# A change to a kernel

A Trainium2 kernel in Tile for eight cores. Each change is traced through the code before it is run; then its result is given, and at the end why.

## The kernel

This version passes the check below. Parts that the changes do not touch are left out, as marked.

~~~python
import numpy as np
import ml_dtypes
import concourse.bass as bass
import concourse.tile as tile
from concourse import mybir
FP = mybir.dt.float32
BF = mybir.dt.bfloat16
HF = mybir.dt.float16
ACT = mybir.ActivationFunctionType
ALU = mybir.AluOpType
AX = mybir.AxisListType
B = 2
S = 256
D = 128
H = 8
HID = 341
CH = [(0, 114), (114, 114), (228, 113)]
NEG = -1.0e30
MESH = ("core_a", "core_b", "hbm")
def input_shard_spec():
    return {
        "L0_attn_embeddings": (MESH, None, None),
        "L0_c": (MESH, None),
    }
def _consts():
    cols = {}
    parts = []
    off = 0
    def add(name, a):
        nonlocal off
        a = np.asarray(a, np.float32)
        full = np.zeros((128, a.shape[1]), np.float32)
        full[: a.shape[0]] = a
        cols[name] = (off, a.shape[1])
        parts.append(full)
        off += a.shape[1]
# ... lines 37 to 53 left out
    e0 = off
    add("wp0", wp[:128])
    add("wp1", wp[128:])
    early = off
    add("blk", r[:, None] // 32 == r[None, :] // 32)
    for q in range(4):
        s_ = np.zeros((128, 128))
        s_[r % 32 == q] = 1
        add("selm%d" % q, s_)
    def ok(i, j):
        return (i >= j) & (i <= j + 64)
# ... lines 65 to 79 left out
    for nm, f in (("tq", np.sqrt(8.0) * sc), ("tk", np.sqrt(8.0) / sc)):
        add(nm, np.tile(np.concatenate([-s_ * f, c * f, s_ * f], 1), (4, 1)))
    add("cen", np.eye(128) - 1.0 / 128)
    add("avg", np.full((128, 128), 1.0 / 128))
    return np.concatenate(parts, 1).astype(np.float16), masks, cols, early, e0
class PB:
    def __init__(self, name, dt=FP):
        self.name, self.dt, self.t, self.left = name, dt, None, 0
LAT = {"PE": 0.2, "DVE": 0.13, "ACT": 0.14, "POOL": 0.16}
class Plan:
    def __init__(self):
        self.ops = []
        self.need = []
        self.avail = {}
    def __call__(self, eng, cost, fn, r=(), w=(), need=0):
        self.ops.append((eng, cost, fn, list(r), list(w)))
        self.need.append(need)
    def solve(self, nbank=8):
        ops = self.ops
        n = len(ops)
        preds = [dict() for _ in range(n)]
        writers, readers = {}, {}
        banks = [[] for _ in range(n)]
        uses = {}
        base = [0.0] * n
        def dep(i, j):
            if i != j:
                a, b = ops[j][0], ops[i][0]
                lat = 0.0 if a == b == "PE" else LAT[a]
                if a != "PE" and b == "PE":
                    lat -= 0.08
                preds[i][j] = max(lat, 0.0)
        for i, (eng, cost, fn, r, w) in enumerate(ops):
            for k in r:
                if k in self.avail:
                    base[i] = max(base[i], self.avail[k])
                for j in writers.get(k, ()):
                    dep(i, j)
                readers.setdefault(k, []).append(i)
            for k in w:
                if isinstance(k, PB):
                    if k not in writers:
                        banks[i].append(k)
                    for j in writers.get(k, ()):
                        dep(i, j)
                rd = readers.pop(k, [])
                for j in rd:
                    dep(i, j)
                if [j for j in rd if j != i]:
                    writers[k] = []
                writers.setdefault(k, []).append(i)
            for k in set(x for x in r + w if isinstance(x, PB)):
                uses[k] = uses.get(k, 0) + 1
        succ = [[] for _ in range(n)]
        for i in range(n):
            for j, l in preds[i].items():
                succ[j].append((i, l))
        prio = [0.0] * n
        for i in range(n - 1, -1, -1):
            prio[i] = ops[i][1] + max([l + prio[k] for k, l in succ[i]], default=0.0)
        left = dict(uses)
        free = [0.0] * nbank
        efree = {"PE": 0.0, "DVE": 0.0, "ACT": 0.0, "POOL": 0.0}
        npred = [len(p) for p in preds]
        rt = list(base)
        ready = {e: [i for i in range(n) if npred[i] == 0 and ops[i][0] == e] for e in efree}
        out = []
        fin = [0.0] * n
        while len(out) < n:
            best = None
            for e, lst in ready.items():
                cand = []
                for i in lst:
                    st = max(rt[i], efree[e])
                    nb = len(banks[i])
                    if nb:
                        nb = max(nb, self.need[i])
                        if len(free) < nb:
                            continue
                        st = max(st, sorted(free)[nb - 1])
                    cand.append((st, i))
                if not cand:
                    continue
                m = min(cand)[0]
                st, i = min(((st, i) for st, i in cand if st <= m + 0.02), key=lambda x: -prio[x[1]])
                if best is None or (st, -prio[i]) < (best[0], -prio[best[1]]):
                    best = (st, i)
            assert best is not None, "no bank order"
            st, i = best
            eng, cost, fn, r, w = ops[i]
            ready[eng].remove(i)
            free.sort()
            del free[: len(banks[i])]
            f = st + cost
            efree[eng] = f
            fin[i] = f
            out.append((st, i))
            for k in set(x for x in r + w if isinstance(x, PB)):
                left[k] -= 1
                if left[k] == 0:
                    free.append(f + 0.15)
            for k, l in succ[i]:
                rt[k] = max(rt[k], f + l)
                npred[k] -= 1
                if npred[k] == 0:
                    ready[ops[k][0]].append(k)
        self.makespan = max(fin)
        self.order = [i for st, i in sorted(out)]
        self.start = dict((i, st) for st, i in out)
        return self.order
def P_(cols):
    return cols / 1200.0
def V_(cols, rate=1.04, ptr=0):
    return 0.065 + cols * rate / 1000.0 + 0.06 * ptr
def A_(cols, psum=True, ptr=0):
    return (0.05 if psum else 0.093) + cols * 0.000833 + 0.093 * ptr
def kernel(tc: tile.TileContext, ins: dict, outs: list) -> None:
    nc = tc.nc
    pe, dve, act, pool = nc.tensor, nc.vector, nc.scalar, nc.gpsimd
    blob, masks, cols, early, e0 = _consts()
    table = nc.inline_tensor(blob, name="const_blob")
# ... lines 201 to 207 left out
    ):
        def SB(name, shape, dt):
            return wp.tile(list(shape), dt, name=name)
        x = SB("x", [128, 2, 2, D], BF)
        cst = SB("cst", [128, ncol], HF)
        cT = SB("cT", [128, 2], BF)
        wmod = SB("wmod", [128, 6, D], BF)
        G = SB("G", [64, D], BF)
# ... lines 216 to 224 left out
        def C(name):
            o, n = cols[name]
            return cst[:, o : o + n]
        nrow = 64 + 64 + 128 + 128 + 128 + 682
        rows = SB("rows", [1, 2, nrow], BF)
        o = 0
        ro = {}
        for nm, n in (("q_scale", 64), ("k_scale", 64), ("ln_g", 128), ("ln_b", 128), ("b2", 128), ("b1", 682)):
# ... lines 233 to 235 left out
        wqkv, wqk, wo, w1, w2 = [], [], [], [], []
# ... lines 237 to 260 left out
        def const(name, v, dt=FP, shape=(128, 1)):
            t = SB(name, shape, dt)
            dve.memset(t[:], v)
            return t
        onescol = const("onescol", 1.0, BF)
        ones = const("ones", 1.0, HF, (128, 128))
        eps = const("eps", 1e-5)
        tiny = const("tiny", 6e-20)
        ln256 = const("ln256", float(np.log(256.0)))
        one = const("one", 1.0, BF, (1, 1))
        xT = SB("xT", [128, 2, S], FP)
# ... lines 272 to 281 left out
        O = Plan()
        O.avail = {
            "x": 2.4, "c": 2.8, "wmod": 4.0, "cst0": 4.3, "G": 4.5, "cst1": 4.8, "rows": 8.5, "wqkv0": 6.0, "cst2": 8.2,
            "identb": 8.4, "msk": 8.9, "wo0": 9.6, "w10": 10.0, "w20": 10.6, "wqkv1": 12.0, "wo1": 12.5, "w11": 13.0, "w21": 13.5,
        }
        cpool = [0]
        def T(nm, shape=(128, 2), dt=FP):
            cpool[0] += 1
            return SB("%s_%d" % (nm, cpool[0]), shape, dt)
        def mm(out, l_, r_, start=True, stop=True, **kw):
            pe.matmul(out, l_, r_, start=start, stop=stop, **kw)
        th, den, om = T("th"), T("den"), T("om")
        scs = [T("sc", dt=BF) for _ in range(3)]
        O("ACT", A_(2, False), lambda: act.activation(th[:], cT[:], ACT.Exp, scale=-1.0), ["c"], ["th"])
        O("DVE", V_(2), lambda: dve.tensor_scalar(den[:], th[:], 1.0, None, ALU.add), ["th"], ["den"])
        O("DVE", V_(16), lambda: dve.reciprocal(den[:], den[:]), ["den"], ["den2"])
        O("DVE", V_(2), lambda: dve.tensor_mul(om[:], den[:], cT[:]), ["den2"], ["om0"])
        for q in range(3):
            O("DVE", V_(2), lambda q=q: dve.tensor_copy(scs[q][:], om[:]), ["om%d" % q], ["sc%d" % q])
            if q < 2:
                O("DVE", V_(2), lambda q=q: dve.tensor_sub(om[:], om[:], scs[q][:]), ["sc%d" % q], ["om%d" % (q + 1)])
        p_c = PB("p_c")
        for q in range(3):
            def f(q=q):
                for s in range(6):
                    mm(p_c.t[:, 2 * s : 2 * s + 2], wmod[:, s, :], scs[q][:], q == 0 and s == 0, q == 2, skip_group_check=True)
# ... lines 308 to 310 left out
        O("DVE", V_(12), lambda: dve.tensor_scalar(mod1[:], pcv(), 1.0, None, ALU.add), [p_c], ["mod1"])
        O("DVE", V_(12), lambda: dve.tensor_copy(modT[:], pcv()), [p_c], ["modT"])
        sgn, cgT, ca06 = T("sgn", (128, 2, 2)), T("cgT", (128, 2, 2)), T("ca06")
        O("DVE", V_(4), lambda: dve.tensor_scalar(sgn[:], modT[:, 2:6:3, :], 0.0, None, ALU.is_ge), ["modT"], ["sg0"])
        O("DVE", V_(4), lambda: dve.tensor_scalar(sgn[:], sgn[:], 2.0, -1.0, ALU.mult, ALU.add), ["sg0"], ["sg1"])
        O("DVE", V_(4), lambda: dve.tensor_mul(cgT[:], sgn[:], modT[:, 2:6:3, :]), ["sg1"], ["cg0"])
        O(
            "DVE", V_(4), lambda: dve.scalar_tensor_tensor(cgT[:], cgT[:], 0.25, sgn[:], ALU.max, ALU.mult), ["cg0"], ["cgT"],
        )
        O("DVE", V_(2), lambda: dve.tensor_scalar(ca06[:], mod1[:, 1, :], 0.6, None, ALU.mult), ["mod1"], ["ca06"])
        cg = T("cg", (128, 2, 2, D), HF)
        dgb = T("dgb", (128, 2, D), HF)
        for b in range(2):
            p_m = PB("p_m")
            for i in range(2):
# ... lines 326 to 328 left out
                    "DVE", V_(128, 0.26, 1), lambda dg=dg, src=src: dve.tensor_scalar(dg[:], ident, src, None, ALU.mult),
                    ["cst0", "cgT" if i else "ca06"], [("dg", b, i)],
                )
                O(
                    "PE", P_(128), lambda p_m=p_m, i=i, dg=dg: mm(p_m.t[:, 128 * i : 128 * i + 128], ones[:], dg[:]),
                    [("dg", b, i)], [p_m],
                )
            O(
                "ACT", A_(256), lambda p_m=p_m, b=b: act.copy(
                    cg[:, b, :, :], p_m.t[:, :256].rearrange("p (i d) -> p i d", i=2)
                ), [p_m], [("cg", b)],
# ... lines 340 to 343 left out
        O("DVE", V_(1), lambda: dve.tensor_scalar(gss[:], gss[:], 1e-16, None, ALU.max), ["gss"], ["gss2"])
        O("ACT", A_(1, False), lambda: act.activation(gl[:], gss[:], ACT.Ln), ["gss2"], ["gl"])
        O("ACT", A_(1, False), lambda: act.activation(grs[:], gl[:], ACT.Exp, scale=-0.5), ["gl"], ["grs"])
        O("DVE", V_(128, 0.26, 1), lambda: dve.tensor_scalar(gn[:], G[:], grs[:], None, ALU.mult), ["grs"], ["gn"])
        p_g = PB("p_g", HF)
        O("PE", P_(64), lambda: pe.transpose(p_g.t[:, :64], gn[:], ident[0:64, 0:64]), ["gn", "cst0"], [p_g])
        O("ACT", A_(64), lambda: act.copy(gnT[:], p_g.t[:, :64]), [p_g], ["gnT"])
        O("POOL", 0.5, lambda: pool.tensor_scalar(G4[:, :D], G[:], 0.4, None, ALU.mult), ["G"], ["G4"])
        for l in range(2):
            for j in range(2):
                for g in range(2):
                    O(
                        "POOL", 0.34, lambda l=l, j=j, g=g: pool.tensor_copy(
                            wqk[l][:, j, g, :, :, :], wqkv[l][:, j, 4 * g : 4 * g + 4, :, :].rearrange("k h r e -> k r h e")
                        ), ["wqkv%d" % l], [("wqk", l, j)],
                    )
        p_v = PB("p_v")
        colT = T("colT", (128, 2, 8))
        rep = T("rep", (1, 2, 4, 4, 32), BF)
        b1c = T("b1c", (114, 2, 6))
        for l in range(2):
            for j, nm in ((0, "q_scale"), (2, "k_scale")):
                for hf in range(2):
                    rr = rows[:, l, ro[nm] + 32 * hf : ro[nm] + 32 * hf + 32]
                    O(
                        "POOL", 0.23, lambda l=l, j=j, hf=hf, rr=rr: pool.tensor_copy(
                            rep[:, l, j + hf, :, :], rr[:, None, :].broadcast_to([1, 4, 32])
                        ), ["rows"], ["rep"],
                    )
        def f():
            first = True
            for l in range(2):
                for j in range(4):
                    mm(p_v.t[:, l * 8 + j : l * 8 + j + 1], rep[:, l, j, :, :], one[:], first, True, skip_group_check=True)
                    first = False
                for j, nm in ((4, "ln_g"), (5, "ln_b"), (6, "b2")):
                    mm(
                        p_v.t[:, l * 8 + j : l * 8 + j + 1], rows[:, l, ro[nm] : ro[nm] + 128], one[:], False, True,
                        skip_group_check=True,
                    )
                for hf in range(2):
                    for c, (c0, cn) in enumerate(CH):
                        f0 = ro["b1"] + hf * HID + c0
                        oo = 16 + l * 6 + hf * 3 + c
                        mm(p_v.t[:cn, oo : oo + 1], rows[:, l, f0 : f0 + cn], one[:], False, True, skip_group_check=True)
        O("PE", 1.7, f, ["rep", "rows"], [p_v])
        def f():
            act.copy(colT[:, :, 0:7], p_v.t[:, :16].rearrange("p (l c) -> p l c", l=2)[:, :, 0:7])
            pb = p_v.t[:, 16:28].rearrange("p (l h c) -> p l h c", l=2, h=2)
            bv = b1c.rearrange("p l (h c) -> p l h c", h=2)
            act.copy(bv[:, :, :, 0:2], pb[:114, :, :, 0:2])
            act.copy(bv[:113, :, :, 2:3], pb[:113, :, :, 2:3])
        O("ACT", 0.2, f, [p_v], ["colT"])
        tabs = [T("tab", (128, 2, 2, 512), HF) for l in range(2)]
        for l in range(2):
            for j, nm in ((1, "tk"), (0, "tq")):
                for hf in range(2):
                    src = C(nm)[:, 256:768] if hf == 0 else C(nm)[:, 0:512]
                    O(
                        "DVE", V_(512, 0.26, 1), lambda l=l, j=j, hf=hf, src=src: dve.tensor_scalar(
                            tabs[l][:, j, hf, :], src, colT[:, l, 2 * j + hf : 2 * j + hf + 1], None, ALU.mult
                        ), ["cst2", "colT"], [("tab", l, j, hf)],
                    )
        xn = T("xn", (128, 2, 2, D), HF)
        z = T("z", (128, 2, 2, D + 1), HF)
        e = T("e", (128, 2, 2, 64), HF)
        eb = T("eb", (128, 2, 2, 64), HF)
        x1 = T("x1", (128, 2, 2, D))
        hn = T("hn", (128, 2, 2, D), HF)
        def layernorm(src, dst, b, tg, keys, bcols):
            st_, mv, t, rs = T("bst", (128, 2, 6)), T("bmv", (128, 2, 2)), T("brl"), T("brs")
            for i in range(2):
                O("DVE", 0.2, lambda i=i: dve.bn_stats(st_[:, i, :], src[:, b, i, :]), keys(i), [(tg, "st", b, i)])
                O("DVE", 0.07, lambda i=i: dve.bn_aggr(mv[:, i, :], st_[:, i, :]), [(tg, "st", b, i)], [(tg, "mv", b)])
            O("ACT", 0.19, lambda: act.activation(t[:], mv[:, :, 1], ACT.Ln, bias=eps[:, 0:1]), [(tg, "mv", b)], [(tg, "l", b)])
            O("ACT", 0.1, lambda: act.activation(rs[:], t[:], ACT.Exp, scale=-0.5), [(tg, "l", b)], [(tg, "rs", b)])
            for i in range(2):
                O(
                    "DVE", bcols, lambda i=i: dve.tensor_scalar(
                        dst[:, b, i, :], src[:, b, i, :], mv[:, i, 0:1], rs[:, i : i + 1], ALU.subtract, ALU.mult
                    ), [(tg, "rs", b), (tg, "mv", b)], [(tg, "n", b, i)],
                )
        def front(b):
            layernorm(x, xn, b, "x", lambda i: ["x"], 0.22)
            xk = [("x", "n", b, 0), ("x", "n", b, 1)]
            p_d, p_dm, p_t = PB("p_d"), PB("p_dm"), PB("p_t")
            d = [C("d0"), C("d1")]
            def f():
                for i in range(2):
                    mm(p_d.t[:, :256], xn[:, b, i, :], d[i], i == 0, i == 1)
            O("PE", P_(512), f, xk + ["cst0"], [p_d])
            sqd, difT = T("sqd", (128, S), BF), T("difT", (128, S), HF)
            m1 = mod1[:, 1, b : b + 1]
            O("ACT", A_(256, True, 1), lambda: act.activation(sqd[:], p_d.t[:, :256], ACT.Square, scale=m1), [p_d, "mod1"], [("sqd", b)])
            O("DVE", V_(256, 1.04, 1), lambda: dve.tensor_scalar(difT[:], p_d.t[:, :256], m1, None, ALU.mult), [p_d, "mod1"], [("difT", b)])
            def f():
                for t in range(2):
                    ts = slice(t * 128, t * 128 + 128)
                    mm(p_dm.t[:, 128 + t : 129 + t], sqd[:, ts], onescol[:])
            O("PE", 0.06, f, [("sqd", b)], [p_dm])
            def f():
                for t in range(2):
                    ts = slice(t * 128, t * 128 + 128)
                    mm(p_dm.t[:, t * 64 : t * 64 + 64], difT[:, ts], gnT[:])
            O("PE", 0.11, f, [("difT", b), "gnT"], [p_dm])
            def f():
                for t in range(2):
                    for i in range(2):
                        mm(p_t.t[:, t * 128 : t * 128 + 128], d[i][:, t * 128 : t * 128 + 128], xn[:, b, i, :], i == 0, i == 1)
# ... lines 453 to 456 left out
            K = lambda *n: [(k, b) for k in n]
            O("DVE", V_(2), lambda: dve.tensor_scalar(msafe[:], mag2(), 1e-18, None, ALU.max), [p_dm], K("msafe"))
            O("DVE", V_(2), lambda: dve.tensor_scalar(val[:], mag2(), 1e-12, None, ALU.is_gt), [p_dm], K("val"))
# ... lines 460 to 464 left out
                "DVE", V_(128), lambda: dve.tensor_reduce(
                    dm[:], p_dm.t[:, :128].rearrange("p (k g) -> p k g", k=2), AX.X, ALU.max, negate=True
                ), [p_dm], K("dm"),
            )
            O("DVE", V_(2), lambda: dve.scalar_tensor_tensor(inv2[:], inv[:], 2.0, val[:], ALU.mult, ALU.mult), K("inv", "val"), K("inv2"))
            O("DVE", V_(2), lambda: dve.tensor_mul(nb[:], dm[:], inv2[:]), K("dm", "inv2"), K("nb"))
# ... lines 471 to 477 left out
            O("DVE", V_(2), lambda: dve.tensor_scalar(t1[:], ex[:], 1.0, None, ALU.add), K("ex"), K("t1"))
            O("DVE", V_(16), lambda: dve.reciprocal(t1[:], t1[:]), K("t1"), K("t2"))
            O("DVE", V_(2), lambda: dve.tensor_scalar(mw[:], t1[:], 2.0, -1.0, ALU.mult, ALU.add), K("t2"), K("mw"))
            O("DVE", V_(2), lambda: dve.scalar_tensor_tensor(alpha[:], mw[:], 0.5, inv2[:], ALU.mult, ALU.mult), K("mw", "inv2"), K("alpha"))
            O("POOL", 0.12, lambda: pool.tensor_copy(z[:, b, :, D : D + 1], mw[:, :, None]), K("mw"), K("z"))
            for t in range(2):
                O(
                    "DVE", V_(128, 1.04, 1), lambda t=t: dve.scalar_tensor_tensor(
                        z[:, b, t, :D], p_t.t[:, t * 128 : t * 128 + 128], alpha[:, t : t + 1], cg[:, b, 0, :], ALU.mult, ALU.mult
                    ), [p_t] + K("alpha", "cg"), K("z"),
# ... lines 488 to 491 left out
                    "DVE", 0.2, lambda t=t: dve.tensor_scalar(
                        eb[:, b, t, :], e[:, b, t, :], esum[:, t : t + 1], mw[:, t : t + 1], ALU.mult, ALU.mult
                    ), K("es", "mw"), K("eb"),
# ... lines 495 to 497 left out
            def f():
                for i in range(2):
                    mm(p_u.t[:64, 0:256], eb[:, b, i, :], w[i], i == 0, i == 1)
            O("PE", P_(512), f, K("eb") + ["cst1"], [p_u])
            U = T("U", (64, 256), HF)
            O("ACT", A_(256), lambda: act.copy(U[:], p_u.t[:64, 0:256]), [p_u], K("U"))
            pv_ = lambda: p_o.t[:, :258].rearrange("p (t d) -> p t d", t=2)
            def f():
                for t in range(2):
                    for i in range(2):
                        mm(pv_()[:, t, :], w[i][:, t * 128 : t * 128 + 128], z[:, b, i, :], t == 0 and i == 0, False, skip_group_check=True)
            O("PE", P_(516), f, K("z") + ["cst1"], [p_o], need=2)
            def f():
                for t in range(2):
                    mm(pv_()[:, t, :], U[:, t * 128 : t * 128 + 128], G4[:], False, True, skip_group_check=True)
            O("PE", P_(258), f, K("U") + ["G4"], [p_o])
            ws, tr = T("ws"), T("tr", (128, 2, D))
            O("DVE", V_(2), lambda: dve.tensor_scalar(ws[:], pv_()[:, :, D], 1e-8, None, ALU.max), [p_o], K("ws"))
# ... lines 516 to 518 left out
                    "DVE", V_(128, 1.04, 1), lambda t=t: dve.scalar_tensor_tensor(
                        tr[:, t, :], pv_()[:, t, :D], ws[:, t : t + 1], cg[:, b, 1, :], ALU.mult, ALU.mult
                    ), [p_o] + K("ws2", "cg"), [("tr", b, t)],
                )
                O("DVE", V_(128), lambda t=t: dve.tensor_add(x1[:, b, t, :], tr[:, t, :], x[:, b, t, :]), [("tr", b, t)], [("x1", b, t)])
            layernorm(x1, hn, b, "y", lambda i: [("x1", b, i)], 0.28)
            p_h = PB("p_h", HF)
            for t in range(2):
                O("PE", P_(128), lambda t=t: pe.transpose(p_h.t[:, t * 128 : t * 128 + 128], hn[:, b, t, :], ident), [("y", "n", b, t)], [p_h])
            sc_, bi = mod1[:, 4, b : b + 1], modT[:, 3, b : b + 1]
            ph = lambda sl: p_h.t[sl, :256].rearrange("p (i t) -> p i t", i=2)
            O(
                "DVE", V_(256, 1.04, 2), lambda: dve.tensor_scalar(
                    xsh[0][:64, b, :].rearrange("p (t i) -> p i t", i=2), ph(slice(0, 64)), sc_[:64, :], bi[:64, :], ALU.mult, ALU.add
                ), [p_h], [("xs", 0, b)],
            )
            def f():
                pp_ = ph(slice(64, 128))
                act.activation(
                    xsh[0][64:128, b, 1:256:2], pp_[:, 0, :], ACT.Identity, scale=sc_[64:128, :], bias=bi[64:128, :]
                )
                act.activation(
                    xsh[0][64:128, b, 2:256:2], pp_[:, 1, :127], ACT.Identity, scale=sc_[64:128, :], bias=bi[64:128, :]
                )
            O("ACT", 0.68, f, [p_h], [("xs", 0, b)])
            O(
                "DVE", V_(256, 1.04, 2), lambda: dve.tensor_scalar(
                    xT[:, b, :].rearrange("p (t i) -> p i t", i=2), ph(slice(0, 128)), sc_, bi, ALU.mult, ALU.add
                ), [p_h], [("xT", b)],
            )
        idr = msk[:, 0:128].rearrange("p (a q) -> p a q", a=2)
        mr = msk[:, 128:640].rearrange("p (a t k) -> p a t k", a=2, t=2)
        rot_ = [T("rot", (128, 2, 2, 512), HF) for b in range(2)]
        sq_ = [[T("sq", (128, 2, 512), BF) for j in range(2)] for b in range(2)]
        lss_ = [[T("lss", (128, 512)) for j in range(2)] for b in range(2)]
        rb_ = [[T("rb", (128, 512)) for j in range(2)] for b in range(2)]
        X_ = [[T("X", (128, 2, 512), HF) for j in range(2)] for b in range(2)]
        mAB = [[[T("mAB", (128, 2, 2, 256), HF) for h in range(2)] for j in range(2)] for b in range(2)]
        P__ = [T("P", (128, 4, 512), HF) for b in range(2)]
        on_ = [T("on", (128, 2, H, 64), HF) for b in range(2)]
        oT_ = [T("oT", (128, 4, 256), HF) for b in range(2)]
        mT_ = [T("mT", (128, 128), BF) for b in range(2)]
        def attention(l, b):
            xk = ("xs", 2 * l, b)
            xs = xsh[2 * l][:, b, :]
            rot, P, on, oT, mT = rot_[b], P__[b], on_[b], oT_[b], mT_[b]
            setL = ["setL%d" % l]
            for j in (1, 0):
                sq, lss, rb, X = sq_[b][j], lss_[b][j], rb_[b][j], X_[b][j]
                px = [PB("p_qk") for _ in range(2)]
                for hf in range(2):
                    def f(hf=hf, j=j, px=px):
                        for g in range(2):
                            mm(px[hf].t[:, g * 256 : g * 256 + 256], wqk[l][:, j, g, hf, :, :], xs)
                    O("PE", P_(512), f, [xk, ("wqk", l, j)], [px[hf]], need=3 - hf)
                    O("ACT", A_(512), lambda hf=hf, sq=sq, px=px: act.activation(sq[:, hf, :], px[hf].t[:], ACT.Square), [px[hf]], [("sq", b, j, hf)])
                p_r = PB("p_r")
                for hf in range(2):
                    O(
                        "PE", P_(512), lambda hf=hf, sq=sq, p_r=p_r: mm(p_r.t[:], C("blk"), sq[:, hf, :], hf == 0, hf == 1),
                        [("sq", b, j, hf), "cst2"], [p_r],
                    )
                O(
                    "ACT", A_(512, True, 1), lambda lss=lss, p_r=p_r: act.activation(lss[:], p_r.t[:], ACT.Ln, scale=65536.0, bias=tiny[:, 0:1]),
                    [p_r] + setL, [("lss", b, j)],
                )
                O(
                    "ACT", A_(512, False, 1), lambda lss=lss, rb=rb: act.activation(rb[:], lss[:], ACT.Exp, scale=-0.5, bias=ln256[:, 0:1]),
                    [("lss", b, j)], [("rb", b, j)],
                )
                for hf in range(2):
                    O(
                        "DVE", V_(512), lambda hf=hf, X=X, rb=rb, px=px: dve.scalar_tensor_tensor(
                            X[:, hf, :], rb[:], 1e12, px[hf].t[:], ALU.min, ALU.mult
                        ), [px[hf], ("rb", b, j)], [("X", b, j, hf)],
                    )
                    def f(hf=hf, X=X, j=j):
                        xin = X[:, hf, :].rearrange("p (g t) -> p g t", g=2)
                        tb = tabs[l][:, j, hf, :].rearrange("p (r t) -> p r t", r=2)
                        dve.tensor_tensor(
                            mAB[b][j][hf][:], xin[:, None, :, :].broadcast_to([128, 2, 2, 256]),
                            tb[:, :, None, :].broadcast_to([128, 2, 2, 256]), ALU.mult,
                        )
                    O("DVE", V_(1024, 0.52), f, [("X", b, j, hf), ("tab", l, j, hf)], [("mAB", b, j)])
                O(
                    "DVE", V_(1024, 0.52), lambda j=j: dve.tensor_add(
# ... lines 605 to 607 left out
            for i, t0 in enumerate((0, 64, 128)):
                p = PB("p_v2")
                O("PE", P_(512), lambda p=p, t0=t0: mm(p.t[:], xs[:, t0 : t0 + 128], wqkv[l][:, 2, :, :, :]), [xk, "wqkv%d" % l], [p])
                O(
                    "ACT", A_(512), lambda p=p, i=i: act.copy(vaug[b][i][:, :, 0:64], p.t.rearrange("p (h d) -> p h d", h=H)),
                    [p], [("vaug", b, i)],
                )
            def rv(j, hh, r, g, t0, n):
                return rot[32 * hh : 32 * hh + 32, j, r, g * 256 + t0 : g * 256 + t0 + n]
            pss = [PB("p_s%d" % hh) for hh in range(4)]
            def f():
                for ab in range(2):
                    for par in range(2):
                        for hh in range(4):
                            hs = slice(32 * hh, 32 * hh + 32)
                            if par == 0:
                                rhs = mr[hs, ab, None, :, :].broadcast_to([32, 2, 2, 128])
                            else:
                                rhs = mr[hs, ab, 1, None, :].broadcast_to([32, 4, 128])
                            mm(
                                pss[hh].t[64 * par : 64 * par + 64, :], idr[hs, ab, :], rhs, ab == 0, False,
                                tile_position=(32 * hh, 64 * par), skip_group_check=True,
                            )
            O("PE", P_(1024) + 0.11, f, [("X", b, 0, 1), ("X", b, 1, 1), "msk"], pss)
            def f():
                for g in range(2):
                    for p_ in range(2):
                        for r in range(2):
                            for par in range(2):
                                for hh in range(4):
                                    k0 = 0 if p_ == 0 else 64 + 64 * par
                                    mm(
                                        pss[hh].t[64 * par : 64 * par + 64, g * 256 + p_ * 128 : g * 256 + p_ * 128 + 128],
                                        rv(0, hh, r, g, 128 * p_ + 64 * par, 64), rv(1, hh, r, g, k0, 128),
                                        False, r == 1, tile_position=(32 * hh, 64 * par), skip_group_check=True,
                                    )
            O("PE", P_(1024) + 0.11, f, [("rot", b, 0), ("rot", b, 1)], pss)
            for hh in range(4):
                O(
                    "DVE", V_(512), lambda hh=hh: dve.tensor_reduce(
                        mt_in[b][:, 32 * hh : 32 * hh + 4], pss[hh].t.rearrange("p (k n) -> p k n", k=4), AX.X, ALU.max, negate=True
                    ), [pss[hh]], [("mt", b)],
                )
            p_mt = PB("p_mt", BF)
            O("PE", P_(128), lambda: pe.transpose(p_mt.t[:, :128], mt_in[b][:], identb[:]), [("mt", b), "identb"], [p_mt, ("pmt", b)])
            O("DVE", V_(128, 0.52), lambda: dve.tensor_copy(mT[:], p_mt.t[:, :128]), [p_mt], [("mT", b)])
            pst = [PB("p_st%d" % hh) for hh in range(4)]
            def f():
                for ab in range(2):
                    for typ in (1, 0):
                        for hh in range(4):
                            hs = slice(32 * hh, 32 * hh + 32)
                            ov = pst[hh].t.rearrange("p (g w q) -> p g w q", g=2, w=4)
                            w0, nw = (1, 3) if typ else (0, 1)
                            mm(
                                ov[:, :, w0 : w0 + nw, :], mr[hs, ab, typ, :],
                                idr[hs, ab, None, None, :].broadcast_to([32, 2, nw, 64]),
                                ab == 0 and typ == 1, False, tile_position=(32 * hh, 0), skip_group_check=True,
                            )
                for g in range(2):
                    for q0, n, k0 in ((0, 128, 0), (128, 64, 64), (192, 64, 128)):
                        for r in range(2):
                            for hh in range(4):
                                mm(
                                    pst[hh].t[:, g * 256 + q0 : g * 256 + q0 + n], rv(1, hh, r, g, k0, 128), rv(0, hh, r, g, q0, n),
                                    False, False, tile_position=(32 * hh, 0), skip_group_check=True,
                                )
            O("PE", P_(2048) + 0.11, f, [("rot", b, 0), ("rot", b, 1), ("pmt", b)], pst)
            def f():
                for g in range(2):
                    for p_ in range(2):
                        for hh in range(4):
                            hs = slice(32 * hh, 32 * hh + 32)
                            mm(
                                pst[hh].t[:, g * 256 + p_ * 128 : g * 256 + p_ * 128 + 128],
                                C("selm%d" % (2 * g + p_))[hs, :], mT[hs, :],
                                False, True, tile_position=(32 * hh, 0), skip_group_check=True,
                            )
            O("PE", P_(512) + 0.11, f, [("mT", b)], pst)
            for hh in range(4):
                O("ACT", A_(512), lambda hh=hh: act.activation(P[:, hh, :], pst[hh].t[:], ACT.Exp), [pst[hh]], [("P", b)])
            vk = [("vaug", b, i) for i in range(3)]
            for p_ in range(2):
                for g in range(2):
                    p_o = PB("p_o2")
                    def f(p_=p_, g=g, p_o=p_o):
                        for hh in range(4):
                            for par in range(2):
                                ki = 0 if p_ == 0 else 1 + par
                                q0 = g * 256 + 128 * p_ + 64 * par
                                mm(
                                    p_o.t[64 * par : 64 * par + 64, hh * 65 : hh * 65 + 65],
                                    P[:, hh, q0 : q0 + 64], vaug[b][ki][:, 4 * g + hh, :], tile_position=(0, 64 * par),
                                )
# ... lines 702 to 705 left out
                    O(
                        "DVE", V_(256), lambda pv=pv, rd=rd, p_=p_, g=g: dve.tensor_tensor(
                            on[:, p_, 4 * g : 4 * g + 4, :], pv()[:, :, :64], rd[:, :, None].broadcast_to([128, 4, 64]), ALU.mult
                        ), [p_o, ("rd", b, p_, g)], [("on", b, p_, g)],
                    )
            for p_ in range(2):
                p_t = PB("p_ot", HF)
                for g in range(2):
                    def f(p_=p_, p_t=p_t, g=g):
                        for c in range(2 * g, 2 * g + 2):
                            pe.transpose(p_t.t[:, c * 128 : c * 128 + 128], on[:, p_, 2 * c : 2 * c + 2, :], ident)
                    O("PE", P_(256), f, [("on", b, p_, g)], [p_t])
                O(
                    "ACT", A_(512), lambda p_=p_, p_t=p_t: act.copy(
                        oT[:, :, 128 * p_ : 128 * p_ + 128], p_t.t[:, :512].rearrange("p (c t) -> p c t", c=4)
                    ), [p_t], [("oT", b, p_)],
                )
            p_y = PB("p_y")
            for p_ in range(2):
                def f(p_=p_):
                    for c in range(4):
                        ts = slice(128 * p_, 128 * p_ + 128)
                        mm(p_y.t[:, ts], wo[l][:, c, :], oT[:, c, ts], c == 0, c == 3)
                O("PE", P_(512), f, [("oT", b, p_), "wo%d" % l], [p_y])
            dst = xsh[2 * l + 1]
            kd = ("xs", 2 * l + 1, b)
            O("DVE", V_(256), lambda: dve.tensor_add(dst[:64, b, :], xT[:64, b, :], p_y.t[:64, :256]), [p_y, ("xT", b)], [kd])
            O(
                "DVE", V_(256), lambda: dve.tensor_add(dst[64:128, b, 1:], xT[64:128, b, :255], p_y.t[64:128, :255]),
                [p_y, ("xT", b)], [kd],
            )
            O("DVE", V_(256), lambda: dve.tensor_add(xT[:, b, :], xT[:, b, :], p_y.t[:, :256]), [p_y, ("xT", b)], [("xT", b)])
        csq_ = [T("csq", (128, 256), BF) for b in range(2)]
        lnv_ = [T("lnv", (128, 256)) for b in range(2)]
        rst_ = [T("rst", (128, 256)) for b in range(2)]
        h_ = [T("h", (128, 256), HF) for b in range(2)]
        hid_ = [T("hid", (114, 3, 256), HF) for b in range(2)]
        ga_ = [[T("ga", (114, 256), HF) for c in range(3)] for b in range(2)]
        xo_ = [T("xo", (128, 256), HF) for b in range(2)]
        mine = [SB("mine%d" % b, [128, 2 * D], BF) for b in range(2)]
        def ffn_a(l, b):
            xs = xsh[2 * l + 1][:, b, :]
            p_c, p_var = PB("p_cen"), PB("p_var")
            K = lambda *n: [(k, b) for k in n]
            csq, lnv, rst, h = csq_[b], lnv_[b], rst_[b], h_[b]
            O("PE", P_(256), lambda: mm(p_c.t[:, :256], C("cen"), xs), [("xs", 2 * l + 1, b), "cst2"], [p_c], need=2)
            O("ACT", A_(256), lambda: act.activation(csq[:], p_c.t[:, :256], ACT.Square), [p_c], K("csq"))
            O("PE", P_(256), lambda: mm(p_var.t[:, :256], C("avg"), csq[:]), K("csq"), [p_var])
            O("ACT", A_(256, True, 1), lambda: act.activation(lnv[:], p_var.t[:, :256], ACT.Ln, bias=eps[:, 0:1]), [p_var], K("lnv"))
            O("ACT", A_(256, False), lambda: act.activation(rst[:], lnv[:], ACT.Exp, scale=-0.5), K("lnv"), K("rst"))
            O("DVE", V_(256), lambda: dve.tensor_mul(h[:], p_c.t[:, :256], rst[:]), [p_c] + K("rst"), K("h0"))
            O(
                "DVE", V_(256, 0.26, 2), lambda: dve.tensor_scalar(h[:], h[:], colT[:, l, 4:5], colT[:, l, 5:6], ALU.mult, ALU.add),
                K("h0") + ["colT"], K("h"),
            )
        def ffn_b(l, b):
            h, hid = h_[b], hid_[b]
            K = lambda *n: [(k, b) for k in n]
            for c, (c0, cn) in enumerate(CH):
                p_g = PB("p_gg")
                ga = ga_[b][c]
                def f(p_g=p_g, c0=c0, cn=cn):
                    mm(p_g.t[:cn, :256], w1[l][:, HID + c0 : HID + c0 + cn], h[:])
                    mm(p_g.t[:cn, 256:], w1[l][:, c0 : c0 + cn], h[:])
                O("PE", P_(512), f, K("h") + ["w1%d" % l], [p_g])
                O(
                    "ACT", A_(256, True, 1), lambda p_g=p_g, ga=ga, c=c, cn=cn: act.activation(
                        ga[:cn, :], p_g.t[:cn, :256], ACT.Gelu, bias=b1c[:cn, l, 3 + c : 4 + c]
                    ), [p_g, "setG%d" % l], [("ga", b, c), ("gelu", l)],
                )
                O(
                    "DVE", V_(256, 1.04, 1), lambda p_g=p_g, ga=ga, c=c, cn=cn: dve.scalar_tensor_tensor(
                        hid[:cn, c, :], p_g.t[:cn, 256:], b1c[:cn, l, c : c + 1], ga[:cn, :], ALU.add, ALU.mult
                    ), [p_g, ("ga", b, c)], [("hid", b, c)],
                )
            p_y = PB("p_y2")
            for c, (c0, cn) in enumerate(CH):
                O(
                    "PE", P_(256), lambda c=c, cn=cn: mm(p_y.t[:, :256], w2[l][:cn, c, :], hid[:cn, c, :], c == 0, c == 2),
                    [("hid", b, c), "w2%d" % l], [p_y],
                )
            if l == 0:
                dst = xsh[2]
                kd = ("xs", 2, b)
                O(
                    "DVE", V_(256, 1.04, 1), lambda: dve.scalar_tensor_tensor(
                        dst[:64, b, :], p_y.t[:64, :256], colT[:64, l, 6:7], xT[:64, b, :], ALU.add, ALU.add
                    ), [p_y, ("xT", b)], [kd],
                )
                O(
                    "DVE", V_(256, 1.04, 1), lambda: dve.scalar_tensor_tensor(
                        dst[64:128, b, 1:], p_y.t[64:128, :255], colT[64:128, l, 6:7], xT[64:128, b, :255], ALU.add, ALU.add
                    ), [p_y, ("xT", b)], [kd],
                )
                O(
                    "DVE", V_(256, 1.04, 1), lambda: dve.scalar_tensor_tensor(
                        xT[:, b, :], p_y.t[:, :256], colT[:, l, 6:7], xT[:, b, :], ALU.add, ALU.add
                    ), [p_y, ("xT", b)], [("xT", b)],
                )
                return
            xo = xo_[b]
            O(
                "DVE", V_(256, 1.04, 1), lambda: dve.scalar_tensor_tensor(
                    xo[:], p_y.t[:, :256], colT[:, l, 6:7], xT[:, b, :], ALU.add, ALU.add
                ), [p_y, ("xT", b)], K("xo"),
            )
            p_z = PB("p_z")
            O("DVE", V_(128, 0.26, 1), lambda: dve.tensor_scalar(dgb[:, b, :], ident, cgT[:, 1, b : b + 1], None, ALU.mult), ["cgT"], K("dgb"))
            def f():
                for i in range(2):
                    mm(p_z.t[:, 128 * i : 128 * i + 128], xo[:, i:256:2], dgb[:, b, :])
            O("PE", P_(256), f, K("xo", "dgb"), [p_z])
            O(
                "DVE", V_(256), lambda: dve.tensor_add(
                    mine[b][:], p_z.t[:, :256], x1[:, b, :, :].rearrange("p i d -> p (i d)")
                ), [p_z], K("mine"),
            )
        for b in range(2):
            front(b)
        for l in range(2):
            for b in range(2):
                attention(l, b)
                ffn_a(l, b)
            O(
                "ACT", 1.28, lambda: act.preload_act_table_set("gelu_and_others"),
                [("rst", 0), ("rst", 1)], ["setG%d" % l],
            )
            for b in range(2):
                ffn_b(l, b)
            if l == 0:
                O("ACT", 1.28, lambda: act.preload_act_table_set("natural_log_exp_and_others"), [("gelu", 0)], ["setL1"])
        order = O.solve()
        print("PLAN", O.makespan)
        ET = mybir.EngineType
        with tc.manual_schedule(engines={ET.PE, ET.DVE, ET.Activation, ET.Pool}):
            for i in order:
                eng, cost, fn, r, w = O.ops[i]
                for k in w:
                    if isinstance(k, PB) and k.t is None:
                        k.t = pp.tile([128, 512 if k.dt == FP else 1024], k.dt, tag="s", name=k.name, bufs=8)
                fn()
        every = SB("every", [128, 2, 8, 2 * D], BF)
        with tc.collective(replica_groups=[list(range(8))], shared_outs=[every[:]], sems=2) as cc:
            for b in range(2):
# ... lines 850 to 856 left out
~~~

## The check

Each version is built for the chip and then run in the instruction-level simulator with its race detector on. The run must end, and the outputs must be finite and agree with the reference within bounds. A version can fail by a data race, a semaphore race, a deadlock, NaN or inf, wrong values, a read of memory that it has not written, or a refusal by the build. The simulator fills memory that was never written with NaN and refuses most reads of bytes that still belong to an earlier tile. Tile gives a tile its slot at its first write; tiles of one tag take their slots in the order in which the code first writes them, while other ready work may be reordered; a deadlock over slots is found when the kernel is built.

## Change 1, to the kernel above

~~~diff
--- before.py
+++ after.py
@@ -90,11 +90,17 @@
     def __init__(self):
         self.ops = []
         self.need = []
+        self.aset = []
+        self.tag = []
+        self.cur = None
         self.avail = {}
-    def __call__(self, eng, cost, fn, r=(), w=(), need=0):
+    def __call__(self, eng, cost, fn, r=(), w=(), need=0, aset=None):
         self.ops.append((eng, cost, fn, list(r), list(w)))
         self.need.append(need)
-    def solve(self, nbank=8):
+        self.aset.append(aset)
+        self.tag.append(self.cur)
+    def solve(self, nbank=8, bias=None):
+        bias = bias or {}
         ops = self.ops
         n = len(ops)
         preds = [dict() for _ in range(n)]
@@ -137,6 +143,8 @@
         prio = [0.0] * n
         for i in range(n - 1, -1, -1):
             prio[i] = ops[i][1] + max([l + prio[k] for k, l in succ[i]], default=0.0)
+        prio = [p + bias.get(t, 0.0) for p, t in zip(prio, self.tag)]
+        cur_set = "L"
         left = dict(uses)
         free = [0.0] * nbank
         efree = {"PE": 0.0, "DVE": 0.0, "ACT": 0.0, "POOL": 0.0}
@@ -157,6 +165,8 @@
                         if len(free) < nb:
                             continue
                         st = max(st, sorted(free)[nb - 1])
+                    if e == "ACT" and self.aset[i] not in (None, cur_set):
+                        st += 1.28
                     cand.append((st, i))
                 if not cand:
                     continue
@@ -168,6 +178,8 @@
             st, i = best
             eng, cost, fn, r, w = ops[i]
             ready[eng].remove(i)
+            if eng == "ACT" and self.aset[i]:
+                cur_set = self.aset[i]
             free.sort()
             del free[: len(banks[i])]
             f = st + cost
@@ -370,13 +382,20 @@
                             rep[:, l, j + hf, :, :], rr[:, None, :].broadcast_to([1, 4, 32])
                         ), ["rows"], ["rep"],
                     )
+        lbc = T("lbc", (128, 2), BF)
+        p_l = PB("p_l")
+        def f():
+            for l in range(2):
+                mm(p_l.t[:, l : l + 1], rows[:, l, ro["ln_b"] : ro["ln_b"] + 128], one[:], l == 0, True, skip_group_check=True)
+        O("PE", 0.15, f, ["rows"], [p_l])
+        O("ACT", A_(2), lambda: act.copy(lbc[:], p_l.t[:, 0:2]), [p_l], ["lbc"])
         def f():
             first = True
             for l in range(2):
                 for j in range(4):
                     mm(p_v.t[:, l * 8 + j : l * 8 + j + 1], rep[:, l, j, :, :], one[:], first, True, skip_group_check=True)
                     first = False
-                for j, nm in ((4, "ln_g"), (5, "ln_b"), (6, "b2")):
+                for j, nm in ((4, "ln_g"), (5, "b2")):
                     mm(
                         p_v.t[:, l * 8 + j : l * 8 + j + 1], rows[:, l, ro[nm] : ro[nm] + 128], one[:], False, True,
                         skip_group_check=True,
@@ -385,15 +404,23 @@
                     for c, (c0, cn) in enumerate(CH):
                         f0 = ro["b1"] + hf * HID + c0
                         oo = 16 + l * 6 + hf * 3 + c
-                        mm(p_v.t[:cn, oo : oo + 1], rows[:, l, f0 : f0 + cn], one[:], False, True, skip_group_check=True)
-        O("PE", 1.7, f, ["rep", "rows"], [p_v])
+                        c1 = hf * HID + c0
+                        mm(p_v.t[:cn, oo : oo + 1], rows[:, l, f0 : f0 + cn], one[:], False, False, skip_group_check=True)
+                        mm(p_v.t[:cn, oo : oo + 1], w1[l][:, c1 : c1 + cn], lbc[:, l : l + 1], False, True, skip_group_check=True)
+        O("PE", 2.5, f, ["rep", "rows", "lbc", "w10", "w11"], [p_v])
         def f():
-            act.copy(colT[:, :, 0:7], p_v.t[:, :16].rearrange("p (l c) -> p l c", l=2)[:, :, 0:7])
+            act.copy(colT[:, :, 0:6], p_v.t[:, :16].rearrange("p (l c) -> p l c", l=2)[:, :, 0:6])
             pb = p_v.t[:, 16:28].rearrange("p (l h c) -> p l h c", l=2, h=2)
             bv = b1c.rearrange("p l (h c) -> p l h c", h=2)
             act.copy(bv[:, :, :, 0:2], pb[:114, :, :, 0:2])
             act.copy(bv[:113, :, :, 2:3], pb[:113, :, :, 2:3])
         O("ACT", 0.2, f, [p_v], ["colT"])
+        w1s = [T("w1s", (128, 2 * HID), HF) for l in range(2)]
+        for l in range(2):
+            O(
+                "POOL", 1.9, lambda l=l: pool.tensor_scalar(w1s[l][:], w1[l][:], colT[:, l, 4:5], None, ALU.mult),
+                ["colT", "w1%d" % l], ["w1s%d" % l],
+            )
         tabs = [T("tab", (128, 2, 2, 512), HF) for l in range(2)]
         for l in range(2):
             for j, nm in ((1, "tk"), (0, "tq")):
@@ -562,7 +589,6 @@
             xk = ("xs", 2 * l, b)
             xs = xsh[2 * l][:, b, :]
             rot, P, on, oT, mT = rot_[b], P__[b], on_[b], oT_[b], mT_[b]
-            setL = ["setL%d" % l]
             for j in (1, 0):
                 sq, lss, rb, X = sq_[b][j], lss_[b][j], rb_[b][j], X_[b][j]
                 px = [PB("p_qk") for _ in range(2)]
@@ -580,11 +606,11 @@
                     )
                 O(
                     "ACT", A_(512, True, 1), lambda lss=lss, p_r=p_r: act.activation(lss[:], p_r.t[:], ACT.Ln, scale=65536.0, bias=tiny[:, 0:1]),
-                    [p_r] + setL, [("lss", b, j)],
+                    [p_r], [("lss", b, j)], aset="L",
                 )
                 O(
                     "ACT", A_(512, False, 1), lambda lss=lss, rb=rb: act.activation(rb[:], lss[:], ACT.Exp, scale=-0.5, bias=ln256[:, 0:1]),
-                    [("lss", b, j)], [("rb", b, j)],
+                    [("lss", b, j)], [("rb", b, j)], aset="L",
                 )
                 for hf in range(2):
                     O(
@@ -685,7 +711,7 @@
                             )
             O("PE", P_(512) + 0.11, f, [("mT", b)], pst)
             for hh in range(4):
-                O("ACT", A_(512), lambda hh=hh: act.activation(P[:, hh, :], pst[hh].t[:], ACT.Exp), [pst[hh]], [("P", b)])
+                O("ACT", A_(512), lambda hh=hh: act.activation(P[:, hh, :], pst[hh].t[:], ACT.Exp), [pst[hh]], [("P", b)], aset="L")
             vk = [("vaug", b, i) for i in range(3)]
             for p_ in range(2):
                 for g in range(2):
@@ -751,13 +777,9 @@
             O("PE", P_(256), lambda: mm(p_c.t[:, :256], C("cen"), xs), [("xs", 2 * l + 1, b), "cst2"], [p_c], need=2)
             O("ACT", A_(256), lambda: act.activation(csq[:], p_c.t[:, :256], ACT.Square), [p_c], K("csq"))
             O("PE", P_(256), lambda: mm(p_var.t[:, :256], C("avg"), csq[:]), K("csq"), [p_var])
-            O("ACT", A_(256, True, 1), lambda: act.activation(lnv[:], p_var.t[:, :256], ACT.Ln, bias=eps[:, 0:1]), [p_var], K("lnv"))
-            O("ACT", A_(256, False), lambda: act.activation(rst[:], lnv[:], ACT.Exp, scale=-0.5), K("lnv"), K("rst"))
-            O("DVE", V_(256), lambda: dve.tensor_mul(h[:], p_c.t[:, :256], rst[:]), [p_c] + K("rst"), K("h0"))
-            O(
-                "DVE", V_(256, 0.26, 2), lambda: dve.tensor_scalar(h[:], h[:], colT[:, l, 4:5], colT[:, l, 5:6], ALU.mult, ALU.add),
-                K("h0") + ["colT"], K("h"),
-            )
+            O("ACT", A_(256, True, 1), lambda: act.activation(lnv[:], p_var.t[:, :256], ACT.Ln, bias=eps[:, 0:1]), [p_var], K("lnv"), aset="L")
+            O("ACT", A_(256, False), lambda: act.activation(rst[:], lnv[:], ACT.Exp, scale=-0.5), K("lnv"), K("rst"), aset="L")
+            O("DVE", V_(256), lambda: dve.tensor_mul(h[:], p_c.t[:, :256], rst[:]), [p_c] + K("rst"), K("h"))
         def ffn_b(l, b):
             h, hid = h_[b], hid_[b]
             K = lambda *n: [(k, b) for k in n]
@@ -765,13 +787,13 @@
                 p_g = PB("p_gg")
                 ga = ga_[b][c]
                 def f(p_g=p_g, c0=c0, cn=cn):
-                    mm(p_g.t[:cn, :256], w1[l][:, HID + c0 : HID + c0 + cn], h[:])
-                    mm(p_g.t[:cn, 256:], w1[l][:, c0 : c0 + cn], h[:])
-                O("PE", P_(512), f, K("h") + ["w1%d" % l], [p_g])
+                    mm(p_g.t[:cn, :256], w1s[l][:, HID + c0 : HID + c0 + cn], h[:])
+                    mm(p_g.t[:cn, 256:], w1s[l][:, c0 : c0 + cn], h[:])
+                O("PE", P_(512), f, K("h") + ["w1s%d" % l], [p_g])
                 O(
                     "ACT", A_(256, True, 1), lambda p_g=p_g, ga=ga, c=c, cn=cn: act.activation(
                         ga[:cn, :], p_g.t[:cn, :256], ACT.Gelu, bias=b1c[:cn, l, 3 + c : 4 + c]
-                    ), [p_g, "setG%d" % l], [("ga", b, c), ("gelu", l)],
+                    ), [p_g], [("ga", b, c)], aset="G",
                 )
                 O(
                     "DVE", V_(256, 1.04, 1), lambda p_g=p_g, ga=ga, c=c, cn=cn: dve.scalar_tensor_tensor(
@@ -789,24 +811,24 @@
                 kd = ("xs", 2, b)
                 O(
                     "DVE", V_(256, 1.04, 1), lambda: dve.scalar_tensor_tensor(
-                        dst[:64, b, :], p_y.t[:64, :256], colT[:64, l, 6:7], xT[:64, b, :], ALU.add, ALU.add
+                        dst[:64, b, :], p_y.t[:64, :256], colT[:64, l, 5:6], xT[:64, b, :], ALU.add, ALU.add
                     ), [p_y, ("xT", b)], [kd],
                 )
                 O(
                     "DVE", V_(256, 1.04, 1), lambda: dve.scalar_tensor_tensor(
-                        dst[64:128, b, 1:], p_y.t[64:128, :255], colT[64:128, l, 6:7], xT[64:128, b, :255], ALU.add, ALU.add
+                        dst[64:128, b, 1:], p_y.t[64:128, :255], colT[64:128, l, 5:6], xT[64:128, b, :255], ALU.add, ALU.add
                     ), [p_y, ("xT", b)], [kd],
                 )
                 O(
                     "DVE", V_(256, 1.04, 1), lambda: dve.scalar_tensor_tensor(
-                        xT[:, b, :], p_y.t[:, :256], colT[:, l, 6:7], xT[:, b, :], ALU.add, ALU.add
+                        xT[:, b, :], p_y.t[:, :256], colT[:, l, 5:6], xT[:, b, :], ALU.add, ALU.add
                     ), [p_y, ("xT", b)], [("xT", b)],
                 )
                 return
             xo = xo_[b]
             O(
                 "DVE", V_(256, 1.04, 1), lambda: dve.scalar_tensor_tensor(
-                    xo[:], p_y.t[:, :256], colT[:, l, 6:7], xT[:, b, :], ALU.add, ALU.add
+                    xo[:], p_y.t[:, :256], colT[:, l, 5:6], xT[:, b, :], ALU.add, ALU.add
                 ), [p_y, ("xT", b)], K("xo"),
             )
             p_z = PB("p_z")
@@ -821,19 +843,14 @@
                 ), [p_z], K("mine"),
             )
         for b in range(2):
+            O.cur = (b, 0)
             front(b)
         for l in range(2):
             for b in range(2):
+                O.cur = (b, l + 1)
                 attention(l, b)
                 ffn_a(l, b)
-            O(
-                "ACT", 1.28, lambda: act.preload_act_table_set("gelu_and_others"),
-                [("rst", 0), ("rst", 1)], ["setG%d" % l],
-            )
-            for b in range(2):
                 ffn_b(l, b)
-            if l == 0:
-                O("ACT", 1.28, lambda: act.preload_act_table_set("natural_log_exp_and_others"), [("gelu", 0)], ["setL1"])
         order = O.solve()
         print("PLAN", O.makespan)
         ET = mybir.EngineType
~~~

### Trace

1. The diff, hunk by hunk.
 - `Plan` gains `aset`, `tag` and `cur`. `solve` gains `bias`, `cur_set`, and a 1.28 penalty on ACT candidates whose set differs. No chip memory is touched.
 - New `lbc` [128,2] BF in SBUF and a new PSUM tile `p_l` (tag "s"), filled by two one-column matmuls.
 - `p_v`: the `ln_b` column goes, `b2` moves from index 6 to 5, and each b1 column gets a second matmul, `w1`^T `lbc`.
 - `colT` copy narrows from 0:7 to 0:6. New `w1s[l]` [128,682] HF is written by Pool.
 - `setL`, `setG`, `gelu` keys and both preloads go.
 - `ffn_a` drops the gain and bias step. `ffn_b` reads `w1s`, and b2 at 5:6.
 - `ffn_b(l, b)` is recorded directly after `ffn_a(l, b)`.

2. Algebra. Before, h = n*g + b and the product was W1^T h + b1. Now (g*W1)^T n + (W1^T b + b1). `w1s` scales row k of `w1` by `colT[k, l, 4]`, which is ln_g on the contraction partition. For hf=1, c=2: c0=228, cn=113, `c1 = hf * HID + c0` = 569, so columns 569..681, the last of 682. `ffn_b` reads `HID + c0` = 569 for the gate with bias `3 + c` = 5. PSUM column for l=1 is 16+6+3+2 = 27, inside the 16:28 copied to `b1c`. For l=0, hf=0, c=0: columns 0..113, PSUM column 16. Indices agree.

3. Does the two-matmul sum in `p_v` really add? The first `rep` matmul has `first` True and M = 4*32 = 128, so it clears the bank's bits in all four quadrants. The Trainium skill's PSUM page says a matmul without that flag overwrites where the bit is clear and adds where it is set. Column 16: the rows matmul (False, False) finds clear bits, overwrites 114 partitions and sets the column's bits in four quadrants. The `w1` matmul (False, True) covers the same 114 partitions and adds. Column 18, cn=113, also has both matmuls on one footprint. No later start=True falls in this tile, since `first` is False afterwards. The sum is right.

4. `p_l`: l=0 starts and clears; l=1 writes column 1 with start False onto a clear bit and overwrites. Both columns are written before `act.copy(lbc[:], p_l.t[:, 0:2])`, on all 128 partitions. `lbc` is BF from a BF row times 1.0, so nothing is lost.

5. Are unwritten PSUM columns read? Per l, columns written are 0..3, 4, 5. The copy now takes `[:, :, 0:6]`; columns 6 and 7 stay unread. All four printed `6:7` uses of b2 in `ffn_b` become `5:6`. `colT[:, l, 5:6]` as ln_b was read only in the removed tensor_scalar of `ffn_a`. Lines 605 to 607 are left out, in the rotary add, and are not guessed at.

6. Operand legality. `w1` [128,cn] is the stationary operand with `lbc` [128,1]: contraction 128, output [cn,1]. The dtype of `w1` is on left-out lines; a BF/HF mix already occurs in `mm(p_r.t[:], C("blk"), sq...)`, HF with BF. The Pool op reads SBUF `w1`, takes an fp32 [128,1] pointer in SBUF and writes SBUF, so PSUM is not touched by Pool. `w1s` with `h` is HF with HF. Before padding, SBUF growth is 2*682*2 = 2728 bytes per partition plus 4 for `lbc`, while nothing is removed; the total cannot be formed from the printed lines.

7. Emission order decides semantics, since `fn()` is called in plan order. Is each new read after its write? `p_v` op reads "rep", "rows", "lbc", "w10", "w11"; "lbc" is written by the ACT op that reads `p_l`. `colT` op reads `p_v`. `w1s` reads "colT". `p_gg` reads "w1s". `b1c` is filled in the op that writes "colT", so the Gelu bias is ordered through `w1s`, as is b2. The "colT" key dropped from `ffn_a` is replaced by this chain.

8. Reuse of `h_[b]` across layers. The multiply now writes `K("h")` directly. For l=1 the plan pops the readers of ("h",b), the three l=0 `p_gg` ops, and orders the new write after them. `csq`, `lnv`, `rst`, `ga`, `hid` keep their keys with (k,b). Recording ffn_b for b=0 before attention for b=1 changes no order within one b, and these buffers and keys are per b.

9. Removed edges. `setG` made Gelu wait for both `rst`; `setL1` made layer 1's Ln wait for a Gelu. Neither carried data. Could an activation now run under the wrong table? The Trainium skill states that a function missing from the active set gives wrong, smooth values, and that a pass normally places a load before each activation that needs one. The explicit ops were named preloads, hence advance placements; without them extra loads may occur between Gelu and Ln/Exp groups. That costs time. How the builder places loads under the manual schedule is not printed.

10. Can the plan order deadlock over slots? With the penalty, `st` is raised before `f = st + cost`, so successors still start after predecessors, and `sorted(out)` stays topological. New tiles are first written only by PE ops, whose `st` is monotone through `efree`. A bank returns at f+0.15 of its last user and a taker starts no earlier, so its release users precede it in emission and at most eight tiles live at once.

11. Can greedy planning meet `assert best is not None`? Freed `ffn_b` work may mix with the other batch. `p_gg` frees itself through ACT and DVE without another bank. `p_y2` holds one bank while the later `p_gg` tiles need one. `p_qk` is guarded by need 3 then 2, `p_cen` by 2. `pss` reaches its reduces without a further bank once `tabs` is filled, since `rot` comes from `X` and `tabs`. `pst` waits on `mT`, whose transpose precedes it through "pmt". A stall would need eight banks held by groups that still want another; one batch's `p_y2` plus the other batch's guarded tiles stay below that. `p_l` lives only early and releases through one ACT copy.

12. Timing of `p_v`: it now waits for "w11" at 13.0 and delays the tables. PE then sits on a DMA wait at worst, and that DMA's issue depends on nothing shown in the plan. `bias` defaults to {} and `prio` gains 0.0.

13. Weighing. No printed fault stands. The riskiest new access is the accumulating `w1` matmul into the b1 columns of `p_v`; the rows matmul with `False, False` onto bits cleared by the first `rep` matmul closes it. Residual doubt lies with table loads without preloads, the new bank order, and rounding of `w1s` to fp16. The forecast is that it passes.

Verdict before the run: it passes the check (chance of passing: 82 in 100).

### Result

The version passed the check.

## Why change 1 passed

A near version read memory that it had not written, or went out of bounds:

~~~text
concourse.bass_interp.WorkerFailure: Worker process crashed during simulation: 1 (exit code 1), 2 (exit code 1), 3 (exit code 1), 4 (exit code 1), 5 (exit code 1), 6 (exit code 1), 7 (exit code 1), 8 (exit code 1)
Worker 1 raised RuntimeError: Attempt to read data for psum tensor p_v_536 (id: 16) accessed memory that's potentially conflicting with
- p_m_468 (line 862, id: 11)
(The other workers' errors are in this exception's `raised`, and on stderr.)
~~~

From that version to this one (the hunks that bear on the fault; 2 others are left out):

~~~diff
--- before.py
+++ after.py
@@ -396,5 +396,5 @@
                     mm(p_v.t[:, l * 8 + j : l * 8 + j + 1], rep[:, l, j, :, :], one[:], first, True, skip_group_check=True)
                     first = False
-                for j, nm in ((4, "ln_g"), (6, "b2")):
+                for j, nm in ((4, "ln_g"), (5, "b2")):
                     mm(
                         p_v.t[:, l * 8 + j : l * 8 + j + 1], rows[:, l, ro[nm] : ro[nm] + 128], one[:], False, True,
@@ -410,5 +410,5 @@
         O("PE", 2.5, f, ["rep", "rows", "lbc", "w10", "w11"], [p_v])
         def f():
-            act.copy(colT[:, :, 0:7], p_v.t[:, :16].rearrange("p (l c) -> p l c", l=2)[:, :, 0:7])
+            act.copy(colT[:, :, 0:6], p_v.t[:, :16].rearrange("p (l c) -> p l c", l=2)[:, :, 0:6])
             pb = p_v.t[:, 16:28].rearrange("p (l h c) -> p l h c", l=2, h=2)
             bv = b1c.rearrange("p l (h c) -> p l h c", h=2)
~~~

The easiest place to break was the copy out of `p_v`. Dropping the `ln_b` column leaves a hole in the columns written per layer, while the copy takes one contiguous range. Here `for j, nm in ((4, "ln_g"), (5, "b2"))` closes the hole: with `rep` on 0 to 3, columns 0 to 5 (l=0) and 8 to 13 (l=1) are written. The copy `colT[:, :, 0:6]` reads exactly those. The b2 readers move to `colT[:, l, 5:6]`, so index 6 is not used in any printed line.

The near version kept `(6, "b2")` and copied `0:7`. Its columns 5 and 13 had no writer, yet the copy read them. Its message says the read of `p_v_536` touched memory "potentially conflicting with" `p_m_468`: an earlier tile of tag "s" in which `ones` times `dg` filled 256 columns. The message names the pair of tiles; the columns follow from the code. Two other hunks of that difference are not printed. The missing writer and the copy over its columns are both in the printed hunks, so the stale read follows from these lines alone.

The rule, from the stated check, is that most reads of bytes still belonging to an earlier tile are refused, and the near version's copy was such a read. The folded sums are right too: each b1 column's first matmul overwrites cleared bits and the second adds, by the Trainium skill's PSUM page.

The trace in hindsight. Step 5 decided it, counting columns 0 to 5 against the copy's `0:6`; step 3 closed the accumulation. Step 9 is too weak in "wait for a Gelu": all six layer-0 Gelus (two b, three c) wrote `("gelu", l)`, so the second preload waited for all six. Step 8 is false in "keep their keys with (k,b)" for `ga` and `hid`: those are `("ga", b, c)` and `("hid", b, c)`. Step 11 rested on an unfinished bank count and step 9 on unprinted table-load placement. The pass settles, for the build and simulator, that the planner found a bank order, slots did not deadlock, and values without the three preload ops (two of the Gelu set, one of the log-exp set) and with fp16 `w1s` stay within bounds. Chip behaviour: not run.

To carry over. When a change removes one column from a packed PSUM tile, list the columns still written and compare them with the range that the evacuating copy reads, then check that every reader of the copied tile uses the moved index.
